# A change to a kernel

A Trainium2 kernel in raw Bass. Each change is traced through the code before it is run; then its result is given, and at the end why.

## The inputs

The reference program's inputs, by name, type and shape:

~~~text
x: float32 [16, 64, 128]
ctx_1024: float32 [16, 1601, 128]
mask_BxS2_bk0: bool [16, 1601]
L0_xattn_Wq: float32 [128, 1024]
L0_xattn_Wkv: float32 [128, 2048]
L0_xattn_Wo: float32 [1024, 128]
L0_xattn_ln1_w: float32 [128]
L0_xattn_ln1_b: float32 [128]
L0_xattn_ln2_w: float32 [128]
L0_xattn_ln2_b: float32 [128]
L0_attn_norm_w: float32 [128]
L0_attn_norm_b: float32 [128]
L0_attn_W_in: float32 [128, 256]
L0_attn_W_gate: float32 [128, 256]
L0_attn_W_dt: float32 [256, 256]
L0_attn_b_dt: float32 [256]
L0_attn_W_B: float32 [256, 16]
L0_attn_W_C: float32 [256, 16]
L0_attn_A_log: float32 [256, 16]
L0_attn_W_out: float32 [256, 128]
L0_ffn_g1: float32 [128]
L0_ffn_g2: float32 [128]
L0_ffn_Wq: float32 [128, 128]
L0_ffn_Wkc: float32 [32, 128]
L0_ffn_Wvc: float32 [32, 128]
L0_ffn_Wo: float32 [128, 128]
L0_ffn_Wr: float32 [8, 128]
L0_ffn_expert_bias: float32 [8]
L0_ffn_sW1: float32 [128, 128]
L0_ffn_sW2: float32 [128, 128]
L0_ffn_sW3: float32 [128, 128]
L0_ffn_eW1: float32 [8, 128, 128]
L0_ffn_eW2: float32 [8, 128, 128]
L0_ffn_eW3: float32 [8, 128, 128]
L1_xattn_g1: float32 [128]
L1_xattn_b1: float32 [128]
L1_xattn_g2: float32 [128]
L1_xattn_b2: float32 [128]
L1_xattn_Wq: float32 [128, 1024]
L1_xattn_Wkv: float32 [128, 2048]
L1_xattn_Wout: float32 [1024, 128]
L1_attn_in_proj_w: float32 [512, 128]
L1_attn_conv_w: float32 [256, 1, 4]
L1_attn_conv_b: float32 [256]
L1_attn_A_log: float32 [4]
L1_attn_dt_w: float32 [4, 256]
L1_attn_dt_b: float32 [4]
L1_attn_B_w: float32 [256, 256]
L1_attn_C_w: float32 [256, 256]
L1_attn_D: float32 [4]
L1_attn_ln_w: float32 [256]
L1_attn_ln_b: float32 [256]
L1_attn_out_proj_w: float32 [128, 256]
L1_ffn_w_gate: float32 [352, 128]
L1_ffn_w_up: float32 [352, 128]
L1_ffn_w_down: float32 [128, 352]
~~~

## The kernel

This version passes the check below. Parts that the changes do not touch are left out, as marked.

~~~python
from contextlib import ExitStack
import numpy as np
import concourse.bass as bass
from concourse import mybir
F32 = mybir.dt.float32
F16 = mybir.dt.float16
BF16 = mybir.dt.bfloat16
U8 = mybir.dt.uint8
U32 = mybir.dt.uint32
I32 = mybir.dt.int32
ALU = mybir.AluOpType
ACT = mybir.ActivationFunctionType
AX = mybir.AxisListType
P = 128
B, L, D = 16, 64, 128
TOK = B * L
NT = TOK // P
PAIRS = B // 2
S = 1601
CT = S // P
TAIL = S - CT * P
KT = CT + 1
H, DH = 16, 64
# ... lines 24 to 30 stand in the diff
FREST = FI - (FT - 1) * P
FWIDTH = [P] * (FT - 1) + [FREST]
BIG = 3.0e38
SCORE_UNIT = 4.0
# ... lines 35 to 38 left out
    def __init__(self, eng, sem, base=0):
        self.eng, self.sem, self.base, self.n = eng, sem, base, 0
# ... lines 41 to 50 left out
NORM_STEPS = KT + 5 + 1 + RSQRT_STEPS
STATS_OF = ((0, 3), (3, 6), (6, 9), (9, 11), (11, KT))
# ... lines 53 to 75 left out
    for _ in range(n):
# ... lines 77 to 79 left out
    made = glob["sem"](f"{name}_made")
# ... lines 81 to 91 left out
def cross_attention(nc, glob, name, ctx_dram, mask_dram, w_dram):
    masked = mask_dram is not None
    ident, fold, xres = glob["ident"], glob["fold"], glob["xres"]
    with ExitStack() as st:
        def sb(n, shape, dt=F32):
            return st.enter_context(nc.sbuf_tensor(f"{name}_{n}", shape, dt))
        def sem(n):
            return glob["sem"](f"{name}_{n}")
# ... lines 100 to 106 stand in the diff
        w1, b1, w2, b2 = (vec[:, k:k + 1] for k in range(4))
        x_both = [sb(f"x_both{k}", [P, 2, KT, D], F16) for k in range(2)]
        xT_both = [sb(f"xT_both{k}", [P, 2, KT * P], F16) for k in range(2)]
        if not masked:
            raw = [sb(f"raw{k}", [P, KT, D]) for k in range(2)]
            xt, x16 = sb("xt", [P, KT, D]), sb("x16", [P, 2, KT, D], F16)
            stats_of = [sb(f"xstats{k}", [P, KT, 6]) for k in range(2)]
            xd, xm2, xd2, xmean, xvar = (sb(n, [P, KT]) for n in ("xd", "xm2", "xd2", "xmean", "xvar"))
            xr, xrt, xrv = sb("xr", [P, KT]), sb("xrt", [P, KT]), sb("xrv", [P, KT])
# ... lines 116 to 120 left out
        latT_hi_ready, lat16_ready, prep_done = sem("latT_hi_ready"), sem("lat16_ready"), sem("prep_done")
        qk_hi_ready, qk_lo_ready, lnT_ready, lnT_hi_ready, latT_lo_ready = (
            sem(n) for n in ("qk_hi_ready", "qk_lo_ready", "lnT_ready", "lnT_hi_ready", "latT_lo_ready"))
# ... lines 124 to 129 stand in the diff
        def load_raw(sp, n, par, i):
            src = ctx_dram[bass.ds(n, 1), :, :].rearrange("o s d -> (o s) d")
            sp.dma_start(raw[par][:, 0:CT, :], src[0:CT * P, :].rearrange("(p j) d -> p j d", j=CT)).then_inc(raw_in[par], 16)
            sp.dma_start(raw[par][0:TAIL, CT, :], src[CT * P:S, :]).then_inc(raw_in[par], 16)
            sp.dma_start(raw[par][TAIL:P, CT, :], src[S - P:S - TAIL, :]).then_inc(raw_in[par], 16)
        def kept(n):
            return kept_rows[bass.ds(n, 1), :, :, :, :].rearrange("o p s j d -> (o p) s j d")
        def load_x(sp, n, par):
            sp.dma_start(x_both[par][:, :, :, :], kept(n)).then_inc(x_kept[par], 16)
        def turned_part(sp, n, par, s, j, k):
            rows = kept_rows[bass.ds(n, 1), :, s:s + 1, j:k, :].rearrange("o p s j d -> (o p) (s j d)")
            out = xT_both[par][:, s, j * P:k * P].rearrange("p (j k) -> p j k", k=P)
            return sp.dma_start(out, rows, transpose=True)
        def load_xT_front(sp, n, par):
            turned_part(sp, n, par, 0, 0, FRONT).then_inc(xT_front[par], 16)
        def load_xT_rest(sp, n, par):
            turned_part(sp, n, par, 0, FRONT, KT).then_inc(xT_back[par], 16)
            turned_part(sp, n, par, 1, 0, KT).then_inc(xT_low[par], 16)
# ... lines 148 to 151 left out
        def wait_alone(eng, sem, value):
            if not isinstance(value, int):
# ... lines 154 to 156 left out
        def halves(pool, n):
            if not (isinstance(n, int) and n == 0):
# ... lines 159 to 162 left out
            pool.tensor_tensor(x16[:, 1, :, :], xt[:, :, :], x16[:, 0, :, :], ALU.subtract).then_inc(x16_ready, 1)
        x_step = [None]
        def context_stats(v, wait, n, par, i, part):
# ... lines 166 to 169 left out
            if part == AGGR:
                x_step[0] = Steps(v, norm_steps, n * NORM_STEPS)
                x_step[0].n = KT
# ... lines 173 to 176 left out
            elif part == AGGR:
                if not (isinstance(n, int) and n == 0):
# ... lines 179 to 181 left out
                steps.mark(v.tensor_tensor(xd[:, :], even, odd, ALU.subtract))
# ... lines 183 to 195 left out
        def normal_tile(eng, j, par):
            return eng.tensor_scalar(xt[:, j, 0:D - 1], raw[par][:, j, 0:D - 1], xmean[:, j:j + 1], xr[:, j:j + 1],
                                     ALU.subtract, ALU.mult)
        def context_normal(pool, wait, n, par):
            if not (isinstance(n, int) and n == 0):
                pool.wait_ge(x16_ready, n)
            wait(pool, norm_steps, (n + 1) * NORM_STEPS)
            for j in range(KT):
# ... lines 204 to 207 left out
        with ExitStack() as pre:
# ... lines 209 to 217 left out
            lat, latx = tmp("lat", [P, NT, D]), tmp("latx", [P, NT, D])
# ... lines 219 to 242 left out
            def copy_of(n, made):
                if isinstance(made, tuple):
                    return heads_of(*made), by_heads(n)
                return made[:, :, :].rearrange("p g d -> p (g d)"), slot_of(n)
            with nc.Block() as block:
                @block.sync
                def _(sp):
                    q, kv, o = w_dram["Wq"], w_dram["Wkv"], w_dram["Wo"]
                    for k, n in enumerate(("w1", "b1", "w2", "b2")):
# ... lines 252 to 258 left out
                    if masked:
                        for k in range(2):
                            load_xT_front(sp, k, k)
                            load_xT_rest(sp, k, k)
                        for k in range(2):
# ... lines 264 to 269 stand in the diff
                        if n >= 4:
                            read(pe, n - 4)
                        w = 1024 // len(parts)
                        for k, (fn, a, b) in enumerate(parts):
# ... lines 274 to 280 left out
                    def heads(n, left, right, at):
                        parts = []
                        for h in range(at, at + 8):
                            r = slice(DH * (h % 2), DH * (h % 2) + DH)
# ... lines 285 to 296 left out
                    item(LATX, [(1, latx[:, t, :], ident[:, :]) for t in range(NT)])
                    for k, (m, right) in enumerate(((K_C, kT_c), (K_L, kT_l))):
# ... lines 299 to 303 left out
                    for k, (m, left) in enumerate(((V_C, vT_c), (V_L, vT_l))):
# ... lines 305 to 327 left out
                def _(pool):
                    if not masked:
                        pool.memset(xt[:, :, D - 1:D], 1.0).then_inc(ones_ready, 1)
                    if not masked:
                        pool.wait_ge(ones_ready, 1)
                        pool.wait_ge(norm_steps, NORM_STEPS)
                        for j in range(FRONT, KT):
                            if j == KT - 1:
                                pool.wait_ge(front_normal, 1)
                            ins = normal_tile(pool, j, 0)
# ... lines 338 to 346 stand in the diff
                    for t in range(NT):
                        steps.mark(v.bn_stats(stats[:, t, :], xres[:, t, :]))
                    steps.wait()
# ... lines 350 to 359 left out
                    for t in range(NT):
                        steps.mark(v.tensor_scalar(lat[:, t, :], xres[:, t, :], mv[:, t, 0:1], r2[:, t:t + 1], ALU.subtract, ALU.mult))
                    steps.wait()
                    v.tensor_copy(latx[:, :, 0:D - 1], lat[:, :, 0:D - 1]).then_inc(lat_ready, 1)
                    v.memset(latx[:, :, D - 1:D], 1.0).then_inc(lat_ready, 1)
# ... lines 365 to 374 left out
                    v.tensor_tensor(latT_lo[:, :], slot_of(LATX), latT_hi[:, :], ALU.subtract).then_inc(latT_lo_ready, 1)
                    for n in halved:
                        k = halved[n] - 1
                        v.wait_ge(qk_hi_ready, k + 1)
                        v.tensor_tensor(heads_of(qk_lo[k // 2], 8 * (k % 2)), by_heads(n), heads_of(qk_hi[k // 2], 8 * (k % 2)),
                                        ALU.subtract).then_inc(qk_lo_ready, 1)
                        if k == 1:
                            v.wait_ge(lnT_hi_ready, 1)
                            v.tensor_tensor(lnT_lo[:, :], lnT[:, :], lnT_hi[:, :], ALU.subtract).then_inc(prep_done, 1)
# ... lines 384 to 392 left out
def attention_loop(nc, glob, name, st, sb, sem, psum, held, mask_dram, context_stats, context_normal):
    ident, xres = glob["ident"], glob["xres"]
    lnT_hi, lnT_lo, latT_hi, latT_lo, lat_hi, lat_lo, qk_hi, qk_lo, vo_c, vo_l = (
        held[k] for k in ("lnT_hi", "lnT_lo", "latT_hi", "latT_lo", "lat_hi", "lat_lo", "qk_hi", "qk_lo", "vo_c", "vo_l"))
    masked = mask_dram is not None
    KW = KT * P
    NC_ = HL // P
    TAIL2 = TAIL + TAIL % 2
    MAXW = CT * P + TAIL2 + L
    MAX0 = FRONT * P
    x_kept, xT_front, xT_back, xT_low = (held[k] for k in ("x_kept", "xT_front", "xT_back", "xT_low"))
    load_x, load_xT_front, load_xT_rest, xt_ready = (held[k] for k in ("load_x", "load_xT_front", "load_xT_rest", "xt_ready"))
    if not masked:
        load_raw, store_x, halves = held["load_raw"], held["store_x"], held["halves"]
    x_hi, x_lo = ([held["x_both"][k][:, s, :, :] for k in range(2)] for s in range(2))
    xT_hi, xT_lo = ([held["xT_both"][k][:, s, :] for k in range(2)] for s in range(2))
# ... lines 409 to 415 stand in the diff
    sum_c, sum_l = sb("sum_c", [P, H, 2, L]), sb("sum_l", [P, H, 2, L])
    prod, rec = sb("prod", [P, H, D]), sb("rec", [P, H])
    later_q = prod[:, :, :].rearrange("p h d -> p (h d)")
    warm = sb("warm", [P, 1])
    mx, m8 = sb("mx", [P, NC_, 4]), sb("m8", [P, NC_])
    const_rows = sb("const_rows", [NC_, 2, 2, P], F16)
    shift, shift_rows = sb("shift", [NC_, 2, P]), sb("shift_rows", [NC_, 2, 2, P], F16)
    if masked:
        mrow = [sb(f"mrow{k}", [P, S], U8) for k in range(2)]
        mcol = [sb(f"mcol{k}", [P, KT], U8) for k in range(2)]
        brow = sb("brow", [P, MAXW], BF16)
        bcol = [sb(f"bcol{k}", [P, KT]) for k in range(2)]
# ... lines 428 to 432 left out
    pair_ready = sem("pair_ready")
    aux_ready, aux_free, hi_ready = sem("aux_ready"), sem("aux_free"), sem("hi_ready")
    later_q_used = sem("later_q_used")
    m_ready, const_in, shift_ready, shift_in = sem("m_ready"), sem("const_in"), sem("shift_ready"), sem("shift_in")
# ... lines 437 to 442 stand in the diff
    OUT_STEPS = 3 * 2
    SUM_STEPS = H.bit_length()
    LAG = 1
    LAST = STEPS - 1
    AHEAD = 3
    HOLD = 1
    TURN_BY = LAST - AHEAD - HOLD - 1
    PAUSE = ((0, 1), (1, 0))
    LEAD = (1, 0)
    MAX_ORDER = [*range(0, 2 * NC_, 2), *range(1, 2 * NC_, 2)]
# ... lines 453 to 455 left out
    ODD_ITEMS = 2 * NC_ + 1
    EVEN_ITEMS = Q_ITEMS + ODD_ITEMS
    def items(par, first, last, pre=False):
# ... lines 459 to 465 left out
        if not pre and par == 0 and not first:
            todo += [("out", k) for k in range(OUT_ITEMS)]
        out, u = {}, 1 + LEAD[par]
        for item in todo:
# ... lines 470 to 472 left out
            else:
                u += 1 + {paused: PAUSE[par][0], ("max", 2 * NC_ - 1): PAUSE[par][1], ("out", 0): 1, ("out", 1): 1}.get(item, 0)
        if not pre:
            out[LAST] = [("lat", 0)]
        return out
    def base_items(i, par, first, lat=1):
        outs = 0 if first else OUT_ITEMS
        return i * (ODD_ITEMS + EVEN_ITEMS + OUT_ITEMS + 2 * lat) + (
            EVEN_ITEMS - outs + par * (ODD_ITEMS + lat + outs))
    def order(items):
        return {item: k for k, item in enumerate(x for u in sorted(items) for x in items[u])}
    class At:
        def __init__(self, i, par, first, last, near):
            self.i, self.par, self.first, self.last = i, par, first, last
            self.b = i * 2 + par
            self.half = i * (2 * STEPS) + par * STEPS
            self.n, self.npar, self.ni = self.b + 1, 1 - par, i + par
            self.items = items(par, first, last)
            self.base = base_items(i, par, first)
# ... lines 492 to 496 left out
        def place(self, item):
            return aux
        def before(self, item, bank):
            return self.free(item, bank) - 2
        def ready(self, item, bank=1):
            return 2 * (base_items(self.i, self.par, self.first, 0) + self.index[item]) + 1 + bank
        def free(self, item, bank=1):
            return 2 * (self.base + self.index[item]) + 1 + bank
    class Pre:
        def __init__(self):
            self.n, self.npar, self.ni, self.base = 0, 0, 0, 0
# ... lines 508 to 518 left out
    def every(eng, before, body):
        before(Pre())
        def pair(i, first, last, near=False):
            for par in range(2):
                body(At(i, par, first, last, near))
# ... lines 524 to 528 left out
    def wait_alone(eng, sem, value):
        if not isinstance(value, int):
            value = eng.to_reg(value)
        eng.wait_ge(held["prep_done"], 1)
        eng.wait_ge(sem, value)
    def queries_part(a, bank, aux, q, k):
        src = aux[:, 512 * bank:512 * bank + 512].rearrange("p (c h k l) -> p c h k l", h=2, k=2, l=L)[:, :, :, k, :]
        c = (a % 2) * (NC_ // 2) + bank * (NC_ // 4)
        if k == 0:
            dst = q[a // 2][0][:, c:c + NC_ // 4, :].rearrange("p c (h l) -> p c h l", l=L)
        else:
            dst = q[:, (a // 2) * HL + c * P:(a // 2) * HL + (c + NC_ // 4) * P].rearrange("p (c h l) -> p c h l", h=2, l=L)
        return dst, src
    def later_part(s, q, half):
        c = slice(half * NC_ // 2, (half + 1) * NC_ // 2)
# ... lines 544 to 555 left out
    with nc.Block() as block:
        @block.sync
        def _(sp):
            def load_mask(n, par):
                sp.dma_start(mrow[par][:, :], mask_dram[bass.ds(n, 1), :].to_broadcast([P, S])).then_inc(mask_in[par], 16)
                one = mask_dram[bass.ds(n, 1), :].rearrange("o s -> (o s)")
                sp.dma_start(mcol[par][:, 0:CT], one[0:CT * P].rearrange("(p j) -> p j", j=CT)).then_inc(mask_in[par], 16)
                sp.dma_start(mcol[par][0:TAIL, CT:KT], one[CT * P:S].rearrange("(p o) -> p o", o=1)).then_inc(mask_in[par], 16)
            def row_of(q):
                return q[P - 1:P, :, :]
            def rows_out(at):
                if at.npar == 0:
# ... lines 568 to 570 left out
                sp.dma_start(const_rows[:, :, :, :].rearrange("c s h k -> c (s h k)"), row_of(q_all[at.npar])).then_inc(const_in, 16)
            def rows_in(at):
                sp.wait_ge(shift_ready, at.n + 1)
                sp.dma_start(row_of(q_all[at.npar]), shift_rows[:, :, :, :].rearrange("c s h k -> c (s h k)")).then_inc(shift_in, 16)
# ... lines 575 to 593 left out
            def body(at):
# ... lines 595 to 599 left out
                if at.has_next2:
# ... lines 601 to 604 left out
                    wait_alone(sp, s_ready, at.half + 2 * FRONT)
                    sp.wait_ge(held["prep_done"], 1)
# ... lines 607 to 609 left out
                if at.has_next2:
                    wait_alone(sp, s_ready, at.half + 2 * KT)
                    sp.wait_ge(held["prep_done"], 1)
                    load_xT_rest(sp, at.b + 2, at.par)
                    wait_alone(sp, pv_done, at.half + 2 * KT)
                    sp.wait_ge(held["prep_done"], 1)
                    load_x(sp, at.b + 2, at.par)
            every(sp, before, body)
# ... lines 618 to 648 stand in the diff
                        pe.wait_ge(sum_out, at.b)
                if u == 1 and not (at.first and at.par == 0):
                    pe.wait_ge(sum_out1, at.b)
                pe.matmul(out, v_hi, p_hi[r][rows, :], start=start, stop=False)
                pe.matmul(out, v_hi, p_lo[r][rows, :], start=False, stop=False)
                pe.matmul(out, v_lo, p_hi[r][rows, :], start=False, stop=stop).then_inc(pv_done, 1)
            def outputs(a, at):
                for j, h in enumerate(out_heads(a)):
# ... lines 657 to 659 left out
            def aux_item(at, item):
                kind, a = item
                aux = at.place(item)
# ... lines 663 to 666 left out
                if kind == "q":
                    for bank in range(2):
                        free(bank)
                        for k in range(H // 4):
                            h = (a % 2) * (H // 2) + bank * (H // 4) + k
                            out, s, pair = aux[:, 512 * bank + k * P:512 * bank + (k + 1) * P], a // 2, bass.ds(at.n * L, 2 * L)
# ... lines 673 to 677 left out
                if kind == "max":
                    if a == 0:
                        pe.wait_ge(hi_ready, at.n * HI_PARTS + (HI_PARTS if at.npar == 0 else 4))
                        pe.wait_ge(xT_front[at.npar], (at.ni + 1) * 16)
                    if a == 1:
                        pe.wait_ge(xT_back[at.npar], (at.ni + 1) * 16)
                    if a == NC_ and at.npar == 1:
                        pe.wait_ge(hi_ready, (at.n + 1) * HI_PARTS)
                    lhs = q_hi[0][at.npar][:, a // 2, :]
                    start, end = ((0, MAX0), (MAX0, CT * P + TAIL2))[a % 2]
                    for bank in range(2):
# ... lines 689 to 691 left out
                        ins = pe.matmul(aux[:, 512 * bank:512 * bank + w], lhs, xT_hi[at.npar][:, k:k + w], start=True, stop=True)
                        if a % 2 == 1 and bank == 1:
                            ins = pe.matmul(aux[:, 512 + w:512 + w + L], q_hi[1][at.npar][:, a // 2, :],
                                            latT_hi[:, bass.ds(at.n * L, L)], start=True, stop=True)
# ... lines 696 to 698 left out
                if kind == "turn":
                    if isinstance(at, Pre):
                        keep_clock(pe, aux[:, 512:1024], ident, 14)
                    pe.wait_ge(m_ready, at.n + 1)
                    ins = pe.transpose(aux[0:NC_, 0:P], m8[:, :], ident[:, :])
                elif kind == "out":
                    ins = outputs(a, aux)
                ins.then_inc(aux_ready, 2)
            def before(at):
                for item in at.index:
                    aux_item(at, item)
                keep_clock(pe, acc[0], ident, 14)
                for u in range(AHEAD):
                    scores(u, 0, 0, 0, 0)
            def body(at):
                for u in range(STEPS):
                    if u + AHEAD < STEPS:
                        scores(u + AHEAD, at.par, at.half, at.b, at.i)
                    elif at.has_next and u > LAST - AHEAD + HOLD:
                        k = u + AHEAD - STEPS
                        for k in range(0 if k == HOLD else k, k + 1):
                            scores(k, at.npar, at.half + STEPS, at.n, at.ni)
# ... lines 721 to 727 stand in the diff
                        aux_item(at, item)
            every(pe, before, body)
            k = base_items(PAIRS, 0, False) - EVEN_ITEMS
# ... lines 731 to 736 left out
        def _(act):
            def parts(at, item):
# ... lines 739 to 741 left out
                if a == 0 and not isinstance(at, Pre):
                    act.wait_ge(later_q_used, LATER_PARTS * (at.i + 1))
                    if not at.first:
                        act.wait_ge(sum_steps, at.i * SUM_STEPS)
                for bank in range(2):
                    act.wait_ge(aux_ready, at.ready(item, bank))
                    later, src = queries_part(a, bank, at.place(item), later_q, 1)
                    act.activation(later, src, ACT.Copy, scale=Q_UNIT)
                    high, src = queries_part(a, bank, at.place(item), q_hi, 0)
# ... lines 751 to 763 stand in the diff
                for item in at.index:
                    parts(at, item)
                act.activation(warm[:, :], ident[:, 0:1], ACT.Exp)
            def body(at):
                for u in range(STEPS):
# ... lines 769 to 771 left out
                act.wait_ge(pv_done, at.half + 2 * KT - 1)
                act.activation(sum_c[:, 0:8, at.par, :], acc[0].rearrange("p (h l) -> p h l", l=L), ACT.Copy).then_inc(sum_out, 1)
            every(act, before, body)
        @block.gpsimd
        def _(pool):
            def low(whole, lo, hi):
                return pool.tensor_tensor(lo, whole, hi, ALU.subtract)
            def later_high(at):
                wait_alone(pool, hi_ready, at.n * HI_PARTS)
                if not at.first:
                    wait_alone(pool, s_ready, at.half)
                for half in range(2):
                    for s in range(2):
                        dst, src = later_part(s, q_hi, half)
                        pool.tensor_copy(dst, src).then_inc(hi_ready, 2)
            def later_low(at):
                for half in range(2):
                    for s in range(2):
                        wait_alone(pool, hi_ready, at.n * HI_PARTS + half * 4 + 2 * (s + 1))
                        lo, whole = later_part(s, q_lo, half)
                        hi, _ = later_part(s, q_hi, half)
                        low(whole, lo, hi).then_inc(later_q_used, 1)
            add_mask = dict(scalar1=-1.0, scalar2=BIG, op0=ALU.add, op1=ALU.mult)
            def mask_row(n, par, i):
                if not (isinstance(n, int) and n == 0):
                    wait_alone(pool, shift_ready, n)
                wait_alone(pool, mask_in[par], (i + 1) * 48)
                pool.tensor_scalar(brow[:, 0:CT * P].rearrange("q (j p) -> q j p", j=CT),
                                   mrow[par][:, 0:CT * P].rearrange("q (p j) -> q j p", j=CT), **add_mask)
                pool.tensor_scalar(brow[:, CT * P:CT * P + TAIL], mrow[par][:, CT * P:S], **add_mask)
                pool.tensor_scalar(brow[:, CT * P + TAIL:CT * P + TAIL2], mrow[par][:, S - P:S - P + TAIL2 - TAIL], **add_mask).then_inc(brow_ready, 1)
            def mask_col(n, par, i, exps=None):
                wait_alone(pool, mask_in[par], (i + 1) * 48)
                if exps is not None:
                    wait_alone(pool, p32_ready, exps)
                pool.wait_ge(held["prep_done"], 1)
# ... lines 808 to 816 stand in the diff
                pool.wait_ge(aux_free, free)
                add_heads(pool, steps)
                wait_alone(pool, sum_steps, steps.base + steps.n)
                tile = xres[:, bass.ds(pair, 1), :]
                steps.mark(pool.tensor_tensor(tile, tile, prod[:, 0:1, :], ALU.add))
            def before(at):
                if masked:
                    pool.memset(brow[:, CT * P + TAIL2:MAXW], 0.0).then_inc(once, 1)
                    pool.wait_ge(once, 1)
                    mask_row(0, 0, 0)
                    mask_col(0, 0, 0)
                else:
                    context_normal(pool, wait_alone, 1, 1)
                    halves(pool, 1)
                pair(0)
                if masked:
                    mask_row(1, 1, 0)
            def body(at):
                if at.has_next:
                    if masked:
                        mask_col(at.n, at.npar, at.ni, None if at.first and at.par == 0 else at.half - 2)
                    if at.par == 0:
                        later_high(at)
                        later_low(at)
                if at.par == 0 and not at.first:
                    wait_alone(pool, pv_done, at.half)
                    pair(at.i)
                if at.has_next2:
                    if masked:
                        mask_row(at.b + 2, at.par, at.i + 1)
                    else:
                        context_normal(pool, wait_alone, at.b + 2, at.par)
                        halves(pool, at.b + 2)
                if at.par == 0 and not at.first:
# ... lines 851 to 853 left out
        def _(v):
            def stats_parts(u, at):
# ... lines 856 to 859 left out
                else:
                    early = ([[k] for k in range(AGGR)] if at.first else [[], []]) + rest
                    late = {LAST - AGGR + 1 + k: [k] for k in range(AGGR)}
                return early[u] if u < len(early) else (), late.get(u, ())
            def consume(at, item):
                kind, a = item
                aux = at.place(item)
                if kind == "q":
                    for bank in range(2):
                        v.wait_ge(hi_ready, at.n * HI_PARTS + 2 * a + bank + 1)
                        (hi, src), (lo, _) = (queries_part(a, bank, aux, q, 0) for q in (q_hi, q_lo))
                        v.scalar_tensor_tensor(lo, src, Q_UNIT, hi, ALU.mult, ALU.subtract).then_inc(aux_free, 1)
                if kind == "max":
# ... lines 873 to 875 left out
                    for bank in range(2):
                        w0 = MAX0 * (a % 2) + 512 * bank
                        w = min(512, (MAX0, MAXW)[a % 2] - w0)
                        src, m = aux[:, 512 * bank:512 * bank + w], mx[:, c, 2 * (a % 2) + bank:2 * (a % 2) + bank + 1]
                        if masked:
                            if isinstance(at, Pre):
# ... lines 882 to 888 left out
                    if a == (10 if isinstance(at, Pre) else 1 if at.npar else 2 * NC_ - 3):
# ... lines 890 to 892 left out
                    if a == 2 * NC_ - 1:
                        v.wait_ge(aux_free, at.free(item))
                        v.tensor_reduce(m8[:, :], mx[:, :, :], AX.X, ALU.max).then_inc(m_ready, 1)
                elif kind == "turn":
                    v.wait_ge(aux_ready, at.ready(item))
                    v.wait_ge(const_ready, at.n + 1)
                    if not (isinstance(at.n, int) and at.n == 0):
                        v.wait_ge(shift_in, at.n * 16)
                    turned = aux[0:NC_, 0:P].unsqueeze(1).to_broadcast([NC_, 2, P])
                    v.tensor_tensor(shift_rows[:, :, 0, :], shift[:, :, :], turned, ALU.subtract)
                    v.tensor_tensor(shift[:, :, :], shift[:, :, :], turned, ALU.subtract).then_inc(aux_free, 2)
                    v.wait_ge(aux_free, at.free(item))
                    v.tensor_tensor(shift_rows[:, :, 1, :], shift[:, :, :], shift_rows[:, :, 0, :], ALU.subtract).then_inc(shift_ready, 1)
            def latents_sums(done, par):
                v.wait_ge(pv_done, done)
                v.tensor_copy(sum_l[:, :, par, :], aux.rearrange("p (h l) -> p h l", l=L)).then_inc(aux_free, 2)
            def project(a, at, ready, pair, used=None):
# ... lines 910 to 913 left out
                if a == 0 and not (isinstance(pair, int) and pair == 0):
# ... lines 915 to 930 left out
                        context_stats(v, wait_alone, 1, 1, 0, part)
                for item in at.index:
                    consume(at, item)
# ... lines 934 to 940 stand in the diff
                        latents_sums(at.half, 1 - at.par)
                    two, three = stats_parts(u, at) if not masked else ((), ())
                    for part in two if at.has_next2 else ():
                        context_stats(v, wait_alone, at.b + 2, at.par, at.i + 1, part)
                    for part in three if at.has_next3 else ():
                        context_stats(v, wait_alone, at.b + 3, at.npar, at.ni + 1, part)
                    for item in at.items.get(u - LAG, []):
                        if item[0] == "out":
                            project(item[1], aux, at.ready(item), at.i - 1, LATER_PARTS * (at.i + 1))
                        else:
                            consume(at, item)
                v.wait_ge(pv_done, at.half + 2 * KT)
                v.tensor_copy(sum_c[:, 8:16, at.par, :], acc[1].rearrange("p (h l) -> p h l", l=L)).then_inc(sum_out1, 1)
            every(v, before, body)
            latents_sums(B * STEPS, 1)
# ... lines 956 to 970 left out
def selective_scan(nc, glob, w):
# ... lines 972 to 977 left out
    with ExitStack() as st:
        def sb(n, shape, dt=F32):
            return st.enter_context(nc.sbuf_tensor(f"{name}_{n}", shape, dt))
        def sem(n):
            return glob["sem"](f"{name}_{n}")
# ... lines 983 to 1015 left out
        def half(c):
            return slice(c * CW, (c + 1) * CW)
        class Of:
            def __init__(self, s):
                self.i, self.s, self.q, self.first = s // 2, s, s % 2, s == 0
# ... lines 1021 to 1030 left out
        with nc.Block() as block:
            @block.sync
            def _(sp):
# ... lines 1034 to 1038 left out
                for k, n in enumerate(("norm_w", "norm_b")):
# ... lines 1040 to 1072 left out
            def _(pe):
                def product(dst, parts, made):
                    for c in range(HALVES):
                        for n, (a, b) in enumerate(parts):
                            ins = pe.matmul(dst[:, half(c)], a, b[:, half(c)], start=n == 0, stop=n == len(parts) - 1)
# ... lines 1078 to 1103 left out
                def rows(o):
                    if o.first:
# ... lines 1106 to 1111 left out
                def sums(s, q, start, stop):
                    for k in range(KH):
                        pe.wait_ge(read_ready, s * KH + k + 1)
                        for c in range(HALVES):
                            ins = pe.matmul(y[k][:, half(c)], ident[:, :], read[q][k][:, half(c)], start=start, stop=stop)
                        ins.then_inc(summed, 1)
                rows(Of(0))
# ... lines 1119 to 1122 left out
                rows(Of(1))
# ... lines 1124 to 1138 left out
            def _(act):
# ... lines 1140 to 1159 left out
                def body(o):
                    for k in range(KH):
                        if o.first:
                            act.wait_ge(dt_ready, k + 1)
                        for c in range(HALVES):
                            if not (o.first and k == 0):
                                act.wait_ge(state_ready, o.states(k, c - 1))
                            act.activation(decay[c], dt[k][:, half(c)], ACT.Exp, scale=A[:, k, o.s:o.s + 1]).then_inc(decay_ready, 1)
# ... lines 1168 to 1176 left out
            def _(v):
# ... lines 1178 to 1188 left out
                for k in range(KH):
# ... lines 1190 to 1194 left out
                    v.memset(dt[k][:, :].rearrange("p (b l) -> p b l", l=L)[:, :, 0:1], 1e30).then_inc(dt_ready, 1)
                def body(o):
# ... lines 1197 to 1201 left out
                    for k in range(KH):
                        here = k < o.mine()
# ... lines 1204 to 1216 left out
                for c in range(HALVES):
                    for k in range(KH):
                        v.wait_ge(summed, (N - 1) * KH + k + 1)
                        v.tensor_tensor(drive[k][:, half(c)], y[k][:, half(c)], gate[k][:, half(c)], ALU.mult).then_inc(gated, 1)
# ... lines 1221 to 1226 left out
def expert_block(nc, glob, w):
# ... lines 1228 to 1233 left out
    WR = DK + NE
    WT_ITEMS = [range(0, UP)] + [range(k, min(k + 8, NW)) for k in range(UP, NW, 8)]
    with ExitStack() as st:
        def sb(n, shape, dt=F32):
            return st.enter_context(nc.sbuf_tensor(f"{name}_{n}", shape, dt))
        def sem(n):
            return glob["sem"](f"{name}_{n}")
# ... lines 1241 to 1274 left out
        with nc.Block() as block:
# ... lines 1276 to 1296 left out
            def _(pe):
# ... lines 1298 to 1302 left out
                def weights(n, dst):
                    for k, j in enumerate(WT_ITEMS[n]):
                        rows = WR if j == VR else P
# ... lines 1306 to 1444 left out
            def _(v):
# ... lines 1446 to 1457 left out
                for g in range(GROUPS):
                    steps.link(v.tensor_reduce(mxs[g][:, :, :], scores(g), AX.X, ALU.max))
                    v.tensor_tensor(less[g][:, :, :, :], scores(g), mxs[g][:, :, :].unsqueeze(3).to_broadcast(blocks), ALU.subtract).then_inc(less_ready, 1)
# ... lines 1461 to 1508 left out
                v.tensor_tensor(lg[:, :, :], lg[:, :, :], col[0][:, :].unsqueeze(2).to_broadcast(wide), ALU.subtract).then_inc(rw_less, 1)
# ... lines 1510 to 1518 left out
                v.tensor_tensor(col[0][:, :], best[:, :, 1], best[:, :, 0], ALU.subtract).then_inc(top_less, 1)
# ... lines 1520 to 1547 left out
        ins = steps.mark(v.tensor_copy(parts[r, :], rest[r, :]))
# ... lines 1549 to 1552 left out
def state_space_block(nc, glob, w, w_next):
# ... lines 1554 to 1560 left out
    with ExitStack() as st:
        def sb(n, shape, dt=F32):
            return st.enter_context(nc.sbuf_tensor(f"{name}_{n}", shape, dt))
        def sem(n):
            return glob["sem"](f"{name}_{n}")
# ... lines 1566 to 1571 left out
        until, after, unseen = sb("until", [P, P]), sb("after", [P, P]), sb("unseen", [P, P])
# ... lines 1573 to 1606 left out
        with nc.Block() as block:
# ... lines 1608 to 1628 left out
            def _(pool):
# ... lines 1630 to 1641 left out
                pool.memset(unseen[0:L, L:P], -1e30).then_inc(masks_ready, 1)
                pool.wait_ge(xtok_ready, 2)
                pool.wait_ge(vectors_in, VECTORS_IN)
                pool.tensor_tensor(xskip[:, :, :, :],
                                   xtok[:, :, :, :], skip[:, :].unsqueeze(1).unsqueeze(3).to_broadcast([P, NT, NH, L]), ALU.mult).then_inc(skip_ready, 1)
# ... lines 1647 to 1903 left out
        def sb(n, shape, dt=F32):
            return st.enter_context(nc.sbuf_tensor(f"{name}_{n}", shape, dt))
        def sem(n):
            return glob["sem"](f"{name}_{n}")
# ... lines 1908 to 2006 left out
def perceiver(nc, ins, out):
    with ExitStack() as ctx:
        taken = []
        glob = {"sem": lambda n: taken.append(nc.alloc_semaphore(n)) or taken[-1]}
# ... lines 2011 to 2014 left out
        glob["kept_rows"] = nc.dram_tensor("context_rows", (B, P, 2, KT, D), F16, kind="Internal").ap()
        x_in, x_out = glob["sem"]("x_in"), glob["sem"]("x_out")
# ... lines 2017 to 2056 left out
    arrays, ins = {}, {}
# ... lines 2058 to 2060 left out
        ins[name] = nc.dram_tensor(f"in_{name}", a.shape, mybir.dt.from_np(a.dtype), kind="ExternalInput").ap()
# ... lines 2062 to 2065 left out
~~~

## The check

Each version is built for the chip and then run in the instruction-level simulator with its race detector on. The run must end, and the outputs must be finite and agree with the reference within bounds. A version can fail by a data race, a semaphore race, a deadlock, NaN or inf, wrong values, a read of memory that it has not written, or a refusal by the build. The simulator fills memory that was never written with NaN and refuses most reads of bytes that still belong to an earlier tile.

## Change 1, to the kernel above

~~~diff
--- before.py
+++ after.py
@@ -24,7 +24,7 @@
 INNER = H * DH
 HL = H * L
 HALF = HL // 2
-STEPS = 2 * (KT + 1)
+STEPS = 2 * KT + 1
 FRONT = 7
 FI, FBLOCK = 352, 16
 FT = -(-FI // P)
@@ -100,7 +100,7 @@
         psum = st.enter_context(nc.psum_tensor(f"{name}_psum", [P, 8, 512], F32))
         lnT_hi, lnT_lo = sb("lnT_hi", [P, TOK], F16), sb("lnT_lo", [P, TOK], F16)
         latT_hi, latT_lo = sb("latT_hi", [P, TOK], F16), sb("latT_lo", [P, TOK], F16)
-        lat_hi, lat_lo = sb("lat_hi", [P, NT, D], F16), sb("lat_lo", [P, NT, D], F16)
+        lat_hi, lat_lo = sb("lat_hi", [P, 2, NT, D], F16), sb("lat_lo", [P, 2, NT, D], F16)
         qk_hi, qk_lo = ([sb(f"qk_{part}{s}", [P, H, D], F16) for s in range(2)] for part in ("hi", "lo"))
         vo_c, vo_l = sb("vo_c", [P, H, D + 1]), sb("vo_l", [P, H, D + 1])
         vec = sb("vec", [P, 4])
@@ -124,6 +124,7 @@
         x_kept = [sem(f"x_kept{k}") for k in range(2)]
         xT_front, xT_back, xT_low = ([sem(f"{n}{k}") for k in range(2)] for n in ("xT_front", "xT_back", "xT_low"))
         x_stored, x_hi_ready = sem("x_stored"), sem("x_hi_ready")
+        lat_crossed = sem("lat_crossed")
         norm_steps = sem("norm_steps")
         xt_ready, x16_ready, ones_ready = sem("xt_ready"), sem("x16_ready"), sem("ones_ready")
         slot_psum = [psum[:, 2 * k:2 * k + 2, :].rearrange("p a b -> p (a b)") for k in range(4)]
@@ -264,6 +265,11 @@
                             load_x(sp, k, k)
                     else:
                         load_raw(sp, 1, 1, 0)
+                    sp.wait_ge(lat16_ready, 2)
+                    for x in (lat_hi, lat_lo):
+                        for k in range(2):
+                            here, there = (slice(L * q, L * q + L) for q in (k, 1 - k))
+                            sp.dma_start(x[there, 1, :, :], x[here, 0, :, :]).then_inc(lat_crossed, 16)
                 @block.tensor
                 def _(pe):
                     def item(n, parts, by_pairs=False):
@@ -338,9 +344,9 @@
                         ins.then_inc(xt_ready, 1)
                         halves(pool, 0)
                     pool.wait_ge(lat_ready, 2)
-                    pool.tensor_copy(lat_hi[:, :, :], latx[:, :, :]).then_inc(lat16_ready, 1)
+                    pool.tensor_copy(lat_hi[:, 0, :, :], latx[:, :, :]).then_inc(lat16_ready, 1)
                     pool.wait_ge(lat16_ready, 1)
-                    pool.tensor_tensor(lat_lo[:, :, :], latx[:, :, :], lat_hi[:, :, :], ALU.subtract).then_inc(lat16_ready, 1)
+                    pool.tensor_tensor(lat_lo[:, 0, :, :], latx[:, :, :], lat_hi[:, 0, :, :], ALU.subtract).then_inc(lat16_ready, 1)
                 @block.vector
                 def _(v):
                     steps = Steps(v, dve_steps)
@@ -409,7 +415,7 @@
     q_all = [sb(f"q{k}", [P, NC_, 2 * 2 * P], F16) for k in range(2)]
     q_hi, q_lo = ([[q_all[k][:, :, (2 * s + part) * P:(2 * s + part + 1) * P] for k in range(2)] for s in range(2)] for part in range(2))
     latTp = [sb(f"latTp{s}", [P, P], F16) for s in ("hi", "lo")]
-    latp = [sb(f"latp{s}", [P, D], F16) for s in ("hi", "lo")]
+    latp = [sb(f"latp{s}", [P, 2, D], F16) for s in ("hi", "lo")]
     RING = 4
     p_hi = [sb(f"p_hi{k}", [P, HALF], F16) for k in range(RING)]
     p_lo = [sb(f"p_lo{k}", [P, HALF], F16) for k in range(RING)]
@@ -437,6 +443,8 @@
     s_ready, p32_ready, p_hi_ready, p_lo_ready, pv_done = (
         sem("s_ready"), sem("p32_ready"), sem("p_hi_ready"), sem("p_lo_ready"), sem("pv_done"))
     sum_out, sum_out1 = sem("sum_out"), sem("sum_out1")
+    def user_before(u):
+        return u - RING if u >= RING else LAST - (LAST - u) % RING - STEPS
     score = [psum[:, k, :] for k in range(RING)]
     acc = [psum[:, 4 + k, :] for k in range(2)]
     aux = psum[:, 6:8, :].rearrange("p a b -> p (a b)")
@@ -618,31 +626,49 @@
         @block.tensor
         def _(pe):
             def scores(u, par, half, b, i):
-                j, chunks = u // 2, slice((u % 2) * NC_ // 2, (u % 2 + 1) * NC_ // 2)
+                j = u // 2
                 if u == 0:
                     pe.wait_ge(shift_in, (b + 1) * 16)
                     pe.wait_ge(xT_low[par], (i + 1) * 16)
-                if u == 2 * KT and par == 0:
-                    pe.wait_ge(pair_ready, i + 1)
-                s = 1 if j == KT else 0
-                k_hi, k_lo = (latTp[0][:, :], latTp[1][:, :]) if s else (
-                    xT_hi[par][:, j * P:(j + 1) * P], xT_lo[par][:, j * P:(j + 1) * P])
-                if not (isinstance(half, int) and half + u < RING):
-                    pe.wait_ge(p_lo_ready, half + u - RING + 1)
+                if not (isinstance(half, int) and half + user_before(u) < 0):
+                    pe.wait_ge(p_lo_ready, half + user_before(u) + 1)
+                if j == KT:
+                    if par == 0:
+                        pe.wait_ge(pair_ready, i + 1)
+                    rows = slice(L * par, L * par + L)
+                    halves = [(score[u % RING][L * k:L * k + L, :].rearrange("p (c k) -> p c k", k=P),
+                               slice(k * NC_ // 2, (k + 1) * NC_ // 2)) for k in range(2)]
+                    for out, chunks in halves:
+                        pe.matmul(out, latTp[0][:, rows], q_hi[1][par][:, chunks, :], start=True, stop=False)
+                    for out, chunks in halves:
+                        pe.matmul(out, latTp[0][:, rows], q_lo[1][par][:, chunks, :], start=False, stop=False)
+                    for out, chunks in halves:
+                        ins = pe.matmul(out, latTp[1][:, rows], q_hi[1][par][:, chunks, :], start=False, stop=True)
+                    ins.then_inc(s_ready, 1)
+                    return
+                chunks = slice((u % 2) * NC_ // 2, (u % 2 + 1) * NC_ // 2)
+                k_hi, k_lo = xT_hi[par][:, j * P:(j + 1) * P], xT_lo[par][:, j * P:(j + 1) * P]
                 out = score[u % RING].rearrange("p (c k) -> p c k", k=P)
-                pe.matmul(out, k_hi, q_hi[s][par][:, chunks, :], start=True, stop=False)
-                pe.matmul(out, k_hi, q_lo[s][par][:, chunks, :], start=False, stop=False)
-                pe.matmul(out, k_lo, q_hi[s][par][:, chunks, :], start=False, stop=True).then_inc(s_ready, 1)
+                pe.matmul(out, k_hi, q_hi[0][par][:, chunks, :], start=True, stop=False)
+                pe.matmul(out, k_hi, q_lo[0][par][:, chunks, :], start=False, stop=False)
+                pe.matmul(out, k_lo, q_hi[0][par][:, chunks, :], start=False, stop=True).then_inc(s_ready, 1)
             def products(u, at):
                 j, r = u // 2, u % RING
                 pe.wait_ge(p_lo_ready, at.half + u + 1)
                 if j == KT:
-                    rows = slice(L * at.par, L * at.par + L)
-                    out, v_hi, v_lo, start, stop = aux[:, (u % 2) * HALF:(u % 2) * HALF + HALF], latp[0][rows, :], latp[1][rows, :], True, True
-                else:
-                    rows = slice(0, P if j < CT else TAIL)
-                    out, v_hi, v_lo = acc[u % 2], x_hi[at.par][rows, j, :], x_lo[at.par][rows, j, :]
-                    start, stop = j == 0, j == CT
+                    sides = [(aux[:, k * HALF:(k + 1) * HALF], slice(L * k, L * k + L)) for k in range(2)]
+                    hi, lo = ([x[rows, (at.par + k) % 2, :] for k, (_, rows) in enumerate(sides)] for x in latp)
+                    for (out, rows), v_hi in zip(sides, hi):
+                        pe.matmul(out, v_hi, p_hi[r][rows, :], start=True, stop=False)
+                    for (out, rows), v_hi in zip(sides, hi):
+                        pe.matmul(out, v_hi, p_lo[r][rows, :], start=False, stop=False)
+                    for (out, rows), v_lo in zip(sides, lo):
+                        ins = pe.matmul(out, v_lo, p_hi[r][rows, :], start=False, stop=True)
+                    ins.then_inc(pv_done, 1)
+                    return
+                rows = slice(0, P if j < CT else TAIL)
+                out, v_hi, v_lo = acc[u % 2], x_hi[at.par][rows, j, :], x_lo[at.par][rows, j, :]
+                start, stop = j == 0, j == CT
                 if u == 0:
                     pe.wait_ge(x_kept[at.par], (at.i + 1) * 16)
                     if not (at.first and at.par == 0):
@@ -721,7 +747,7 @@
                     todo = [x for x in at.items.get(u, []) if x[0] != "lat"]
                     if len(todo) > 1:
                         aux_item(at, todo.pop(0))
-                    if u == LAST - 1:
+                    if u == LAST:
                         pe.wait_ge(aux_free, at.free(("lat", 0)) - 2)
                     products(u, at)
                     for item in todo:
@@ -751,13 +777,13 @@
                     act.activation(high, src, ACT.Copy, scale=Q_UNIT).then_inc(hi_ready, 1)
             def probabilities(u, at):
                 j, r = u // 2, u % RING
-                rows = slice(L * at.par, L * at.par + L) if j == KT else slice(0, P if j < CT else TAIL)
+                rows = slice(0, TAIL if j == CT else P)
                 bias = {"bias": bcol[at.par][rows, j:j + 1]} if masked and j < KT else {}
                 if masked and u == 0:
                     act.wait_ge(bcol_ready, at.b + 1)
                 act.wait_ge(s_ready, at.half + u + 1)
                 if not (at.first and at.par == 0 and u < RING):
-                    act.wait_ge(pv_done, at.half + u - RING + 1)
+                    act.wait_ge(pv_done, at.half + user_before(u) + 1)
                 act.activation(p_hi[r][rows, :], score[r][rows, :], ACT.Exp, scale=SCORE_UNIT, **bias).then_inc(p_hi_ready, 1)
                 act.activation(score[r][rows, :], score[r][rows, :], ACT.Exp, scale=SCORE_UNIT, **bias).then_inc(p32_ready, 1)
             def before(at):
@@ -808,9 +834,10 @@
                 pool.tensor_scalar(bcol[par][:, 0:CT], mcol[par][:, 0:CT], **add_mask)
                 pool.tensor_scalar(bcol[par][0:TAIL, CT:KT], mcol[par][0:TAIL, CT:KT], **add_mask).then_inc(bcol_ready, 1)
             def pair(i):
+                pool.wait_ge(held["lat_crossed"], 4 * 16)
                 for k, (a, b) in enumerate(((latT_hi, lat_hi), (latT_lo, lat_lo))):
                     pool.tensor_copy(latTp[k][:, :], a[:, bass.ds(i * P, P)])
-                    ins = pool.tensor_copy(latp[k][:, :], b[:, bass.ds(i, 1), :].rearrange("p o d -> p (o d)"))
+                    ins = pool.tensor_copy(latp[k][:, :, :], b[:, :, bass.ds(i, 1), :].rearrange("p k o d -> p k (o d)"))
                 ins.then_inc(pair_ready, 1)
             def outputs(pair, free):
                 steps = Steps(pool, sum_steps, pair * SUM_STEPS)
@@ -934,7 +961,7 @@
             def body(at):
                 for u in range(STEPS):
                     j, r = u // 2, u % RING
-                    rows = slice(L * at.par, L * at.par + L) if j == KT else slice(0, P if j < CT else TAIL)
+                    rows = slice(0, TAIL if j == CT else P)
                     v.wait_ge(p32_ready, at.half + u + 1)
                     v.tensor_tensor(p_lo[r][rows, :], score[r][rows, :], p_hi[r][rows, :], ALU.subtract).then_inc(p_lo_ready, 1)
                     if u == 1 and not (at.first and at.par == 0):
~~~

### Trace

1. The diff, in order.
 - `STEPS`: 28 becomes 27 (KT = 13, CT = 12, TAIL = 65).
 - `lat_hi`, `lat_lo`: a middle dimension of 2.
 - New semaphore `lat_crossed`.
 - Pre block, sync: waits `lat16_ready` 2, then four DMAs copy plane 0 to plane 1, swapping 64-row halves.
 - Pre block, pool: writes plane 0.
 - `latp` becomes [P, 2, D].
 - `user_before(u)` is new.
 - PE `scores` and `products`: one latent step replaces two, using score slot 2 and both aux banks.
 - PE body: the aux wait moves from `LAST - 1` to `LAST`.
 - Act `probabilities` and vector body: rows are 0..128 for the latent step, and the `pv_done` wait uses `user_before`.
 - `pair`: waits `lat_crossed` 64 and copies both planes.
 - Derived without an edit: `LAST` = 26, `TURN_BY` = 21, `at.half` = 27·b.

2. Crossed latents. Tile t holds a pair, with the even batch on rows 0-63 and the odd on 64-127. For k = 0 the DMA puts rows 0-63 of plane 0 on rows 64-127 of plane 1; k = 1 does the reverse. `products` takes plane `(at.par + k) % 2`. par 0: k 0 gives plane 0 rows 0-63 (even), k 1 gives plane 1 rows 64-127 (even). par 1: k 0 gives plane 1 rows 0-63 (odd), k 1 gives plane 0 rows 64-127 (odd). All are right. Four DMAs of 16 make 64, and `pool.wait_ge(held["lat_crossed"], 4 * 16)` needs all of it, so no partial count can pass. The contents of `held` are in lines left out.

3. Ring slots. `user_before`: u=0 gives 26-2-27 = -3 (step 24, slot 0); u=1 gives -2 (step 25, slot 1); u=2 gives -1 (step 26, slot 2); u=3 gives -4 (step 23, slot 3). Each is the true last user. For half = 0 and u < 4 the sum is negative, so `scores` skips the wait; u = 4 waits for `p_lo_ready` 1. Act's `pv_done` wait for u=0 of the next half is half-2, the count after step 24. The slots are safely handed over.

4. Can PE block itself at a boundary? At u=23 it issues scores(26). At u=24 neither branch runs (24 > 24 is false). At u=25, k = 1 equals HOLD, so scores 0 and 1 of the next half go out, waiting on p_lo of steps 24 and 25. Those need only `s_ready` already issued and `pv_done` half+21 and half+22, both behind PE. At u=26, scores(2) waits for p_lo of step 26, which needs scores(26) from u=23 and `pv_done` half+23. No cycle appears. Whether the capped turn item still follows the last max item at `TURN_BY` 21 rests on lines 459-472, partly left out.

5. Latent scores: two M=64 outputs in one bank, at partitions 0 and 64. The Trainium skill's PSUM page puts the zero region at bank × quadrants written, so the second `start=True` clears quadrants 2 and 3 only, and the interleaved groups survive. Column tiles may share a bank on disjoint partitions. Latent products use row tiles 0 and 64 but banks 6 and 7, so different row tiles never meet in one bank.

6. Aux handover: at u=26 PE waits for `at.free(("lat", 0)) - 2`, the previous item's release. `latents_sums(at.half, ...)` waits for 27 products per half, and the last call uses `B * STEPS`. `sum_c` waits half+25 (step 24, last of acc[0]) and half+26 (step 25, last of acc[1]). These counts hold, since the tile steps are still 0..25.

7. `pair(i)` for i > 0 follows `wait_alone(pool, pv_done, at.half)`, so every product and earlier score reading `latp` and `latTp` is done. Likewise `later_high` waits for `s_ready` at.half, covering the one latent score step.

8. Which literals still assume two latent steps? The unchanged line is `mask_col(at.n, at.npar, at.ni, None if at.first and at.par == 0 else at.half - 2)`. It waits `p32_ready` for `exps`, then writes `bcol[npar]`. That buffer was the bias of half b-1, whose parity is npar. With 28 steps, half-2 = 28(b-1)+26, the count after step 25, exactly the last biased step (j = 12). With 27 steps, half-2 = 27(b-1)+25, the count after step 24.

9. Does step 25 still read the bias? u=25 gives j=12 < KT, so both activations use `bcol[at.par][0:65, 12:13]`, and the second makes `p32_ready` 26. Pool needs only 25 before `pool.tensor_scalar(bcol[par][0:TAIL, CT:KT], ...)`, which writes those 65 cells. For b=1: the wait is 25, n=2, npar=0, and Act's step 25 of half 0 may still be reading `bcol[0]`.

10. Could another wait close it? `mask_col` opens pool's body. Before it, in body(0), came `mask_row(2, 0, 1)`, whose `shift_ready` 2 comes from the turn item of half 0. Its PE step is limited by `TURN_BY` = 21 and the vector engine consumes it one step later, so it orders Act only to about step 22. `mask_in` comes from a sync load whose position is left out; the visible sync code after it loads only xT and x. `prep_done` is long past. The `outputs` call in lines 851-853 runs only for par 0 and not first, so it is absent from body(0), and from any par-1 body preceding a par-0 one. Nothing printed orders step 25's reads before the write.

11. Middle trip: b=4 waits 106 = 81+25, again one short of half 3's step 25. The same short count recurs in every masked half with a next batch. It exists only where `mask_dram` is given; that call is in lines left out, though the masked branches indicate one.

12. Weighing: the crossing, ring, PSUM groups and counts come out right, and no deadlock is visible. The stale `at.half - 2` leaves Act's read of `bcol` unordered against pool's write, first at b=1. The expected failure is a data race in SBUF. Wrong values would need the write to land early, and would come second to the detector.

Verdict before the run: it fails with a data race (chance of passing: 8 in 100).

### Result

The version failed with a data race.

~~~text
RaceCondition: Single-core race (core 0)
READ(x1_bcol0) without proper synchronization with prior op WRITE(x1_bcol0) which is Pool instruction #448, but this READ is only synchronized with Pool instructions through #443.
Prior Instruction I-14848 :  PL TensorScalarPtr out=[dt.float32@x1_bcol0_set+12:[[13, 65], [1, 1]]] in=[dt.uint8@x1_mcol0_set+12:[[13, 65], [1, 1]], -1, 300000000000000000000000000000000000000] op0=AluOpType.add reverse0=False op1=AluOpType.mult reverse1=False apply_transpose=False is_tensor_scalar_addr=False is_scalar_tensor_tensor=False is_tensor_tensor_scan=False negate_second_output=False  update:S[x1_bcol_ready]++1
Current Instruction I-13755 : ACT Activation wait:S[x1_pv_done]>=22 out=[dt.float16@x1_p_hi1_set:[[512, 65], [1, 512]]] in=[dt.float32@x1_psum_set+512:[[4096, 65], [1, 512]], dt.float32@x1_bcol0_set+12:[[13, 65], [1, 1]], 4, 0] func=ActivationFunctionType.Exp  update:S[x1_p_hi_ready]++1
~~~

## Trying a fix

Steps 8 and 9: the ACT read with `pv_done` >= 22, `p_hi1` and `bcol0` column 12 is step 25 of half 0; Pool #448 writes those 65 cells. The repair must supply `p32_ready` 26 at b=1, `at.half - 1`. No other printed line shows the slip.

~~~diff
--- before.py
+++ after.py
@@ -862,5 +862,5 @@
                 if at.has_next:
                     if masked:
-                        mask_col(at.n, at.npar, at.ni, None if at.first and at.par == 0 else at.half - 2)
+                        mask_col(at.n, at.npar, at.ni, None if at.first and at.par == 0 else at.half - 1)
                     if at.par == 0:
                         later_high(at)
~~~

`at.half - 1` is 27(b-1)+26, reached when step 25's second activation completes; both biased reads on the Scalar engine are then over before the Pool write. The wait concerns the previous half only and that half needs nothing from this Pool body, so no deadlock should follow. The remaining risk is a later fault in left-out lines, such as the mask loads or item placement, that this race hid. Chance of passing: 84 in 100.

The patched version passed the check.

The pass confirms the new count and shows no second fault under this check; the patched version was not run on a chip. The patch cures the fault: `mask_col` now waits for the last biased step and no longer. It gives up the overlap of that refill with step 25's biased reads, and keeps the whole change. The ring, the crossing and the PSUM groups passed together, none tested alone.

## Why change 1 failed

A buffer may be refilled only by a write that is ordered after its last reader; here the order comes from a count, which must include that reader. Before the change the latent chunk took two steps, so `at.half - 2` named exactly the end of the biased steps; with one latent step the offset that names it is 1. The Trainium skill's architecture overview calls unsynced concurrent access to one memory a real hazard, so a chip could use another batch's mask (not run).

The trace in hindsight. Steps 8 and 9 decided it. One claim to correct is step 11's "in every masked half with a next batch": at b=0 `exps` is None, so no count is short there. Its b=4 figure, 106 = 81 + 25, recounts correctly, as do the values of `user_before`. Step 10 rested on the left-out `mask_in` load and on where `outputs` runs; the result settles that nothing there closed the gap for this pair. Step 4's turn item rested partly on left-out lines. The pass of the patched version leaves no fault that the check finds in the crossing, the ring or that item.

To carry over. When a change alters the number of steps per half, recompute every wait written as a literal offset from the half's base, on every engine, unchanged lines included, and compare the count with the last step that reads the buffer.
